# A change to a kernel

A Trainium2 kernel in raw Bass for eight cores. Each change is traced through the code before it is run; then its result is given, and at the end why.

## The inputs

From the reference program:

~~~python
kernel_name = 'mk_conv_seq_d2_conv_nchw64_r2_8c1685'
~~~

The reference program's inputs, by name, type and shape, before any split over the cores:

~~~text
x: float32 [32, 32, 32, 32]
L0_conv_pe_g: float32 [32]
L0_conv_pe_b: float32 [32]
L0_conv_norm1_g: float32 [2, 32]
L0_conv_norm1_b: float32 [2, 32]
L0_conv_qkv_w: float32 [2, 32, 96]
L0_conv_qkv_b: float32 [2, 96]
L0_conv_proj_w: float32 [2, 32, 32]
L0_conv_proj_b: float32 [2, 32]
L0_conv_rpb: float32 [2, 225, 8]
L0_conv_norm2_g: float32 [2, 32]
L0_conv_norm2_b: float32 [2, 32]
L0_conv_fc1_w: float32 [2, 32, 64]
L0_conv_fc1_b: float32 [2, 64]
L0_conv_fc2_w: float32 [2, 64, 32]
L0_conv_fc2_b: float32 [2, 32]
L1_conv_Wg: float32 [16, 32]
L1_conv_bg: float32 [16]
L1_conv_Wz: float32 [32, 16]
L1_conv_bz: float32 [32]
~~~

## The kernel

This version passes the check below. Parts that the changes do not touch are left out, as marked.

~~~python
from contextlib import ExitStack
import numpy as np
import concourse.bass as bass
from concourse import mybir
F32 = mybir.dt.float32
F32R = mybir.dt.float32r
ACT = mybir.ActivationFunctionType
ALU = mybir.AluOpType
AX_X = mybir.AxisListType.X
P = 128
CORES = 8
C, SIDE = 32, 32
QUAD = P // C
IMGS = QUAD
TOK = SIDE * SIDE
WS, SHIFT, NH = 8, 4, 8
HD = C // NH
WTOK = WS * WS
# ... lines 19 to 22 left out
HALF = 512
HALVES = TOK // HALF
UNITS0 = (SIDE // WS) * (SIDE // (2 * WS))
GCOL = 32
EXP_AND_LN, GELU = 6, 10
def shape_constants():
# ... lines 29 to 46 left out
    ind = np.zeros((P, 4, 2, WTOK), f)
# ... lines 48 to 63 left out
    cls = np.zeros((P, 2, WTOK), f)
    off = np.zeros((P, 3, WTOK), f)
# ... lines 66 to 81 left out
    at, spans = 0, {}
# ... lines 83 to 89 left out
def lay_out(w):
# ... lines 91 to 95 left out
        for name, key, at in (("n1g", "norm1_g", 0), ("n1b", "norm1_b", 0), ("n2g", "norm2_g", 0), ("n2b", "norm2_b", 0),
                              ("qb", "qkv_b", 0), ("kb", "qkv_b", C), ("vb", "qkv_b", 2 * C), ("pb", "proj_b", 0),
                              ("f2b", "fc2_b", 0), ("f1b0_", "fc1_b", 0), ("f1b1_", "fc1_b", C)):
# ... lines 99 to 113 left out
    table = w["rpb"].transpose(0, 2, 1)
# ... lines 115 to 118 left out
def build(nc, x, consts, spans, weights, places, biases, out):
    ctx = ExitStack()
    with ctx:
        def sb(name, shape, dt=F32, where=ctx):
            return where.enter_context(nc.sbuf_tensor(name, shape, dt))
        def sem(name):
            return ctx.enter_context(nc.semaphore(name))
        ps = ctx.enter_context(nc.psum_tensor("ps", [P, 8, HALF], F32))
        xa = sb("xa", [P, TOK])
        xb = sb("xb", [P, TOK])
        cst = sb("cst", [P, consts.shape[1]])
        def const(name):
            return cst[:, spans[name][0]:spans[name][1]]
        ident, centre = const("ident"), const("centre")
# ... lines 133 to 135 left out
        def v(name):
            return wts[:, places[name][0]:places[name][1]]
# ... lines 138 to 148 left out
        folds = sb("folds", [P, 2, 6])
        def fold(blk, c):
            return folds[:, blk, c:c + 1]
# ... lines 152 to 171 left out
        sq = sb("sq", [P, HALVES, HALF])
        lnv = sb("lnv", [P, HALVES, HALF])
# ... lines 174 to 179 left out
        cls = sb("cls", [P, P], F32R)
        off = sb("off", [P, 3, WTOK], F32R)
        ind = sb("ind", [P, 4, P], F32R)
        vx = sb("vx", [P, 2, 4, NH, 32])
        hn = sb("hn", [P, TOK])
        hs = sb("hs", [P, 3, P])
        q32 = sb("q32", [P, 2, 2, WTOK])
# ... lines 187 to 192 stand in the diff
        lden = sb("lden", [P, 4 * WTOK])
        rden = sb("rden", [P, 2, 4, WTOK])
        ots = sb("ots", [P, 2, 4, WTOK])
        s_const = sem("s_const")
        s_x = [sem(f"s_x{h}") for h in range(HALVES)]
        s_wts, s_rest, s_bm, s_biask = (
            sem("s_wts"), sem("s_rest"), sem("s_bm"), [sem(f"s_biask{b}") for b in range(2)])
# ... lines 200 to 206 stand in the diff
            for n in "cen al sq var ln rstd norm aff f1 gelu half f2 mres".split()]
        (a_hs, a_qk, a_v, a_q32, a_k32, a_qm, a_kb, a_qx, a_vx, a_mx, a_red, a_mt, a_mxx, a_s, a_exp,
         a_pv, a_nd, a_den, a_ld, a_rden, a_ots, a_pr, a_res, a_kbd) = [sem("a_" + n) for n in (
             "hs qk v q32 k32 qm kb qx vx mx red mt mxx s exp pv nd den ld rden ots pr res kbd".split())]
        (n_hi, n_lo, n_mx, n_red, n_m8, n_mt, n_cr, n_g, n_gv, n_s, n_exp, n_pv, n_y, n_z, n_nd, n_rcp, n_tmp,
         n_res, n_zero) = [sem("n_" + n) for n in (
             "hi lo mx red m8 mt cr g gv s exp pv y z nd rcp tmp res zero".split())]
        n_ops = [sem(f"n_ops{i}") for i in range(QUAD)]
        n_c = [sem(f"n_c{u}") for u in range(HALVES * IMGS)]
        n_first = [sem(f"n_first{n}") for n in range(2)]
        n_xq = [sem(f"n_xq{u}") for u in range(HALVES * IMGS)]
        n_out = [sem(f"n_out{n}") for n in range(2)]
        def after(eng, signal, count):
            if count > 0:
                eng.wait_ge(signal, count)
# ... lines 222 to 224 left out
        share = const("share")
        def half_cols(t, h):
            return t[:, h * HALF:(h + 1) * HALF]
        def turned(h):
            first = h * HALF + SHIFT * SIDE
# ... lines 230 to 233 left out
        def quarter(n, h, j):
            return (h * HALF + j * P + (SHIFT * SIDE if n == 4 else 0)) % TOK
        def centred(pe, n, h, src):
            for j in range(QUAD):
                at = quarter(n, h, j)
                for i in range(QUAD):
                    r = slice(C * i, C * i + C)
                    mm = nc.tensor.matmul(centres[C * j:C * j + C, i], centre[r, r], src[r, at:at + P], start=True, stop=True)
            mm.then_inc(s_cen[h], 1)
        def variances(pe, n, h):
            pe.wait_ge(s_sq[h], n + 1)
            for i in range(QUAD):
                for j in range(QUAD):
                    r = slice(C * j, C * j + C)
# ... lines 248 to 253 stand in the diff
            nc.tensor.matmul(aligned(h), centre, half_cols(xa, h), start=True, stop=True).then_inc(s_al[h], 1)
        def keep_clock(bank, n):
            for _ in range(n):
                nc.tensor.matmul(ps[:, bank, 0:P], centre, centre, start=True, stop=True)
# ... lines 258 to 270 stand in the diff
            count = min(HALF, TOK - at)
            for first, to, size in ((at, 0, count), (0, count, HALF - count)):
                if size:
                    o = slice(h * HALF + to, h * HALF + to + size)
                    op = nc.vector.tensor_tensor(dst[:, o], src[:, first:first + size], rs[:, h, to:to + size], ALU.mult)
            op.then_inc(s_norm[h], 1)
        def embedded(dve, h):
            dve.wait_ge(s_al[h], 1)
            dve.wait_ge(s_rstd[h], 1)
            nc.vector.scalar_tensor_tensor(half_cols(xa, h), aligned(h), v("pe_g"), rs[:, h], ALU.mult, ALU.mult)\
                .then_inc(s_norm[h], 1)
            dve.wait_ge(s_norm[h], 1)
            nc.vector.tensor_scalar(half_cols(xa, h), half_cols(xa, h), v("pe_b"), None, ALU.add).then_inc(s_aff[h], 1)
        def table(number):
# ... lines 285 to 292 stand in the diff
                for f in range(2):
                    r, o = slice(C * i, C * i + C), C * ((i + f) % QUAD)
                    at = 3 * C + C * f
                    mm = nc.tensor.matmul(hidden(h, f)[o:o + C], level[r, blk, at:at + C], half_cols(hn, h)[r],
                                          start=True, stop=True)
            mm.then_inc(s_f1[h], 1)
        def gelu(act, blk, h, f):
            act.wait_ge(s_f1[h], blk + 1)
            nc.scalar.activation(ge[:, h, f, :], hidden(h, f), ACT.Gelu,
                                 bias=fold(blk, 4 + f)).then_inc(s_gelu[h], 1)
        def contract(pe, blk, h):
            pe.wait_ge(s_gelu[h], 2 * blk + 2)
            for first in range(2):
                for i in range(QUAD):
# ... lines 307 to 313 stand in the diff
                    mm.then_inc(s_half[h], 1)
                    pe.wait_ge(s_half[h], blk + 1)
            mm.then_inc(s_f2[h], 1)
        def mlp_residual(dve, blk, h):
            dve.wait_ge(s_f2[h], blk + 1)
            if blk == 1:
                for part in range(2):
                    at = (h * HALF + part * (HALF // 2) + SHIFT * SIDE) % TOK
                    pieces = [(at, 0, min(HALF // 2, TOK - at))]
                    if at + HALF // 2 > TOK:
# ... lines 324 to 335 stand in the diff
            op.then_inc(s_mres[h], 1)
        def strip(blk, it):
            if blk == 0:
                return [(0, WS, WS * it)]
            if it < SIDE // WS - 1:
                return [(0, WS, WS * it + SHIFT)]
            return [(0, SHIFT, SIDE - SHIFT), (SHIFT, SHIFT, 0)]
# ... lines 343 to 349 stand in the diff
            return u % UNITS0 == UNITS0 - 1
        po, pdn = ps[:, 1, 0:256], ps[:, 1, 256:512]
        def ppr(u):
            bank, at = (1, 0) if last_of_block(u) else (0, 3 * P)
# ... lines 354 to 363 left out
        def half_of(blk, u):
            return (u % UNITS0 // 2) // 2 if blk == 0 else min(u % UNITS0 // 2, 1)
# ... lines 366 to 383 stand in the diff
            def max_scores(u, b, at):
                t = TILES[at]
# ... lines 386 to 391 left out
                    if u == u0:
                        pe.wait_ge(a_kbd, blk + 1)
# ... lines 394 to 400 stand in the diff
                for w in range(2):
                    for i in range(IMGS):
# ... lines 403 to 408 stand in the diff
                    nc.tensor.matmul(o, keyhot[:], bst[:, blk], start=False, stop=False)
                    if kind is not None:
                        nc.tensor.matmul(o, cls[:], off[:, kind].unsqueeze(1).broadcast_to([P, NH, WTOK]),
                                         start=False, stop=False)
                    if i == 0:
# ... lines 414 to 419 stand in the diff
                after(pe, a_nd, u)
                after(pe, a_ld, u)
                for i in range(IMGS):
                    for e in range(2):
                        for g in range(4):
                            h = 2 * g + e
                            mm = nc.tensor.matmul(po[32 * g:32 * g + 32, WTOK * i:WTOK * i + WTOK], vx[:, b, i, h, :],
                                                  ex[:, b, i, WTOK * h:WTOK * h + WTOK], start=(e == 0), stop=(e == 1))
                mm.then_inc(a_pv, 1)
            def denominators(u, b):
                pe.wait_ge(a_nd, u + 1)
                nc.tensor.matmul(pdn, const("shift"), nd[:, b].rearrange("p i n -> p (i n)"),
                                 start=True, stop=True).then_inc(a_den, 1)
            def project(u, b, valued):
                pe.wait_ge(a_ots, u + 1)
                pe.wait_ge(a_vx, valued)
                if not last_of_block(u):
                    after(pe, a_res, u)
                for w in range(2):
                    for i in range(IMGS):
# ... lines 440 to 497 stand in the diff
            def queries(u, b):
                act.wait_ge(a_qk, u + 1)
                after(act, a_qm, u - 1)
                after(act, a_qx, u - 1)
                nc.scalar.activation(q32[:, b], pq, ACT.Identity, bias=fold(blk, 0)).then_inc(a_q32, 1)
            def keys(u, b):
                after(act, a_s, 4 * u - 4)
                after(act, a_kb, 2 * u - 2)
                if u == u0 + 2:
                    act.wait_ge(a_kbd, blk + 1)
                nc.scalar.activation(k32[:, b], pk, ACT.Identity, bias=fold(blk, 1)).then_inc(a_k32, 1)
            def max_queries(u, b):
                act.wait_ge(a_q32, u + 1)
                after(act, a_mx, 4 * u - 4)
                for a in range(2):
                    for j in range(2):
                        r = slice(64 * a + C * j, 64 * a + C * j + C)
                        op = nc.scalar.activation(pairs(qm, b, a)[r, :, j], q32[r, b], ACT.Copy)
                op.then_inc(a_qm, 1)
            def exps(u, b, i):
                after(act, a_pv, u - 1)
                act.wait_ge(a_s, 4 * u + i + 1)
                nc.scalar.activation(ex[:, b, i, :], ps[:, EXP_BANKS[i], :], ACT.Exp).then_inc(a_exp, 1)
            def values(u, b):
# ... lines 522 to 532 left out
                op.then_inc(a_vx, 1)
            def sums_copy(u, b):
                act.wait_ge(a_pv, u + 1)
                after(act, a_ots, u - 1)
                nc.scalar.activation(nd[:, b].rearrange("p i n -> p (i n)"), po, ACT.Copy).then_inc(a_nd, 1)
            def invert_sums(u, b):
                act.wait_ge(a_den, u + 1)
                after(act, a_rden, u)
                nc.scalar.activation(lden[:], pdn, ACT.Ln).then_inc(a_ld, 1)
                act.wait_ge(a_ld, u + 1)
                after(act, a_ots, u - 1)
                nc.scalar.activation(rden[:, b].rearrange("p i n -> p (i n)"), lden[:], ACT.Exp, scale=-1.0)\
                    .then_inc(a_rden, 1)
            queries(u0, 0)
            keys(u0, 0)
# ... lines 548 to 583 stand in the diff
            end = u0 + n
            def spread(u, b):
                dve.wait_ge(a_q32, u + 1)
                after(dve, a_s, 4 * u - 4)
                nc.vector.tensor_tensor(
                    qx[:, b], q32[:, b].unsqueeze(2).broadcast_to([P, 2, NH, WTOK]),
                    head8.unsqueeze(1).unsqueeze(3).broadcast_to([P, 2, NH, WTOK]), ALU.mult).then_inc(a_qx, 1)
# ... lines 591 to 606 left out
            def maxima(u, b, at):
                t = TILES[at]
                dve.wait_ge(a_mx, 4 * u + at + 1)
                nc.vector.tensor_reduce(mneg[:, b, NH * t:NH * t + NH],
                                        ps[:, 2 + at % 2, :].rearrange("p (h m) -> p h m", h=NH), AX_X, ALU.max,
# ... lines 612 to 622 stand in the diff
                it, b = divmod(u - u0, 2)
                dve.wait_ge(a_pr, u + 1)
                for w in range(2):
                    window = ppr(u)[:, w, :].rearrange("p (r s) -> p r s", s=WS)
                    for r, count, y in strip(blk, it):
                        at = rows[:, y:y + count, 16 * b + 8 * w:16 * b + 8 * w + 8]
# ... lines 629 to 663 stand in the diff
            blk = u0 // n
            def stage(u, it, keyed):
# ... lines 666 to 676 left out
            def spread(u, b, staged):
                pool.wait_ge(a_k32, u + 1)
                after(pool, a_mx, 4 * u - 4)
                pool.wait_ge(a_hs, staged)
# ... lines 681 to 713 left out
        def settle(dve, op):
            set_steps[0] += 1
            op.then_inc(s_set, 1)
            dve.wait_ge(s_set, set_steps[0])
        def pool_settle(pool, op):
            pool_steps[0] += 1
# ... lines 720 to 730 stand in the diff
                fold_product(blk, c, v(f"rq{blk}")[0:C, c * C:(c + 1) * C], v(f"n1b{blk}")[0:C])
            for f in range(2):
                mm = fold_product(blk, 4 + f, v(f"r1{blk}")[0:C, f * C:(f + 1) * C], v(f"n2b{blk}")[0:C])
# ... lines 734 to 740 stand in the diff
                nc.vector.tensor_scalar(wp[:, blk, j, :], pfold(blk)[:, 16:16 + C], const("jsel")[:, j:j + 1], None, ALU.mult)
            nc.vector.tensor_scalar(fold(blk, 0), pfold(blk)[:, 0:1], v(f"qb{blk}"), SCALE, ALU.add, ALU.mult)
            for c, name in ((1, "kb"), (2, "vb"), (4, "f1b0_"), (5, "f1b1_")):
                op = nc.vector.tensor_scalar(fold(blk, c), pfold(blk)[:, c:c + 1], v(f"{name}{blk}"), None, ALU.add)
# ... lines 745 to 751 stand in the diff
            for n, w in enumerate((wq, wk, wv)):
                op = nc.gpsimd.tensor_tensor(w[:, blk], level[:, blk, C * n:C * n + C].unsqueeze(1).broadcast_to([P, QUAD, C]),
                                             own, ALU.mult)
            op.then_inc(s_wset, 1)
        def gains(pool, blk):
# ... lines 757 to 759 left out
            nc.gpsimd.tensor_scalar(g[:, 3 * C:], v(f"r1{blk}"), v(f"n2g{blk}"), 0.0, ALU.mult, ALU.add).then_inc(s_gain, 1)
        def plevel(blk):
            return ps[:, 1, 256 * blk:256 * blk + 3 * C + HID]
        def level_tensor(pe):
            pe.wait_ge(s_gain, 2)
            for blk in range(2):
                mm = nc.tensor.matmul(plevel(blk), centre, gained[:, blk], start=True, stop=True)
            mm.then_inc(s_lvl, 1)
        def level_copies(act):
            act.wait_ge(s_lvl, 1)
            for blk in range(2):
                nc.scalar.activation(level[:, blk], plevel(blk), ACT.Copy).then_inc(s_level, 1)
# ... lines 772 to 789 left out
        def bias_masked(kind):
            to, plain = bmq[:, kind], byq[:, 1].rearrange("p (h m) -> p h m", h=NH)
# ... lines 792 to 795 left out
        def bias_high(act):
            act.wait_ge(s_byk, 64)
            nc.scalar.activation(bst[:], byk[:], ACT.Copy).then_inc(s_byhi, 1)
        def bias_low(dve):
            dve.wait_ge(s_byhi, 1)
            nc.vector.tensor_tensor(bst[64:P], byk[64:P], bst[64:P].bitcast(F32), ALU.subtract).then_inc(s_bst, 1)
# ... lines 802 to 804 left out
        def bias_rows_plain(sp):
            sp.wait_ge(s_byr, 1)
            for a in range(2):
                other = slice(64 - 64 * a, 128 - 64 * a)
                for b in range(2):
                    to = kbx[other].rearrange("p b (w a) h m -> p b a w (h m)", a=2)[:, b, a]
                    sp.dma_start(to.bitcast(F32), byr[other].unsqueeze(1).broadcast_to([64, 2, NH * WTOK]).bitcast(F32))\
                        .then_inc(s_bk0, 16)
        def bias_rows(sp, b, ws, kind):
            for a in range(2):
                other = slice(64 - 64 * a, 128 - 64 * a)
                to = kbx[other].rearrange("p b (w a) h m -> p b a w (h m)", a=2)[:, b, a, ws]
                biases_of = bmq[other, kind].rearrange("p h m -> p (h m)").unsqueeze(1)\
                    .broadcast_to([64, ws.stop - ws.start, NH * WTOK])
                sp.dma_start(to.bitcast(F32), biases_of.bitcast(F32)).then_inc(s_biask[b], 16)
# ... lines 820 to 827 left out
        def split(dve, h):
# ... lines 829 to 847 left out
        py = ps[:, 6, :]
# ... lines 849 to 866 left out
        def nl_tensor(pe):
            def max_scores(m):
                i, s = divmod(m, 2 * BLOCKS)
                if s == 0:
                    pe.wait_ge(n_ops[i], OPERANDS)
                if m in (AHEAD, BLOCKS):
                    for signal in n_first:
                        pe.wait_ge(signal, 1 + m // BLOCKS)
                after(pe, n_red, m - 2)
                scores(ps[:, m % 3, :], lop[0:P - 1], rop[0:P - 1], i, *block_and_half(m)).then_inc(n_mx, 1)
# ... lines 877 to 884 left out
            def values(i):
                pe.wait_ge(n_cr, 2 * i + 1)
                for m in range(BLOCKS):
                    mm = nc.tensor.matmul(pg[:, m, :], lop[:, i, m * P:(m + 1) * P], gw[:], start=True, stop=True)
                mm.then_inc(n_g, 1)
            def exp_scores(e):
                u, nb = divmod(e, BLOCKS)
                if nb == 0:
                    pe.wait_ge(n_c[u], 16)
                after(pe, n_exp, e - 2)
                scores(ps[:, 3 + e % 3, :], lop, rop, u // 2, nb, u % 2).then_inc(n_s, 1)
# ... lines 896 to 955 left out
            def invert_sums(u, part):
                at = part * P // 2
                if part == 0:
                    dve.wait_ge(n_nd, u + 1)
                    after(dve, n_tmp, u - 1)
                nc.vector.reciprocal(rcp[:, u % 2, at:at + P // 2], nd2[:, u % 2, P + at:P + at + P // 2])\
                    .then_inc(n_rcp, 1)
# ... lines 963 to 1078 left out
        FOLDED = 4
        @block.sync
        def _(sp):
            sp.dma_start(cst[:, 0:FIRST_CONSTS], consts[:, 0:FIRST_CONSTS]).then_inc(s_const, 16)
            sp.dma_start(wts[:], weights).then_inc(s_wts, 16)
            sp.dma_start(cst[:, FIRST_CONSTS:], consts[:, FIRST_CONSTS:]).then_inc(s_rest, 16)
# ... lines 1085 to 1091 left out
            sp.wait_ge(a_mx, 4 * UNITS0)
# ... lines 1093 to 1102 left out
            for n in range(2):
                sp.wait_ge(n_out[n], 16 * QUAD * PARTS // 2)
        @block.gpsimd
        def _(pool):
# ... lines 1107 to 1112 left out
            pool.wait_ge(s_rest, 16)
            weights_pool(pool, 0)
            def between(u):
# ... lines 1116 to 1122 left out
                pool.wait_ge(a_kb, 2 * UNITS0)
                pool.wait_ge(a_hs, UNITS0)
                pool.wait_ge(a_ots, u - 1)
                for n, kind in enumerate(((PLAIN, RIGHT), (BELOW, BOTH))[u - (UNITS0 - 2)]):
                    bias_masked(kind).then_inc(p_mask, 1)
                    pool.wait_ge(p_mask, 2 * (u - (UNITS0 - 2)) + n + 1)
            att_pool(pool, 0, UNITS0, xb, 1, between)
            pool.wait_ge(a_ots, UNITS0)
            value_weights(pool)
            pool.wait_ge(s_gw, 1)
            def rows_beside(u):
                tile, i = ((lop, 1.0), (rop, 0.0))[u % 2], u // 2
                if i < IMGS:
                    pool.wait_ge(a_kb, 2 * min(UNITS0 + u + 3, 2 * UNITS0))
                    pool.wait_ge(a_hs, min(UNITS0 + u + 4, 2 * UNITS0))
                    pool.wait_ge(a_ots, UNITS0 + max(u - 1, 0))
                    nc.gpsimd.memset(tile[0][3 * C:P, i].bitcast(F32), tile[1]).then_inc(n_zero, 1)
                    pool.wait_ge(n_zero, u + 1)
            att_pool(pool, UNITS0, UNITS0, xa, 3, rows_beside)
            nl_pool(pool)
# ... lines 1143 to 1149 stand in the diff
            variances(pe, 0, 0)
            centred_aligned(pe, 0)
# ... lines 1152 to 1182 stand in the diff
            att_tensor(pe, 0, UNITS0, 2, first_scores, xa)
# ... lines 1184 to 1202 stand in the diff
            variances(pe, 4, 1)
            pe.wait_ge(s_ln[1], 5)
            expand(pe, 1, 1)
            pe.wait_ge(n_zero, 2 * IMGS)
# ... lines 1207 to 1215 left out
        def _(act):
            x_q = x.rearrange("i c h w -> (i c) (h w)")
            for h in range(HALVES):
                act.dma_start(half_cols(xa, h), x_q[:, h * HALF:(h + 1) * HALF]).then_inc(s_x[h], 16)
            for r in range(2):
# ... lines 1221 to 1258 stand in the diff
            table(GELU)
            for f in range(2):
                gelu(act, 1, 1, f)
            table(EXP_AND_LN)
            for h in range(HALVES):
                act.wait_ge(s_mres[h], 2)
            nl_scalar(act)
        @block.vector
# ... lines 1267 to 1295 stand in the diff
                maxima_ahead(m)
            mlp_residual(dve, 1, 1)
            rest()
# ... lines 1299 to 1320 left out
~~~

## The check

Each version is built for the chip and then run in the instruction-level simulator with its race detector on. The run must end, and the outputs must be finite and agree with the reference within bounds. A version can fail by a data race, a semaphore race, a deadlock, NaN or inf, wrong values, a read of memory that it has not written, or a refusal by the build. The simulator fills memory that was never written with NaN and refuses most reads of bytes that still belong to an earlier tile.

## Change 1, to the kernel above

~~~diff
--- before.py
+++ after.py
@@ -187,6 +187,7 @@
         k32 = sb("k32", [P, 2, 2, WTOK])
         mxx = sb("mxx", [P, 2, NH, WTOK], F32R)
         mneg = sb("mneg", [P, 2, 32])
+        mrow = sb("mrow", [P, 32])
         ex = sb("ex", [P, 2, 4, HALF])
         e3 = ex[:].rearrange("p b t n -> p (b t) n")
         nd = sb("nd", [P, 2, 4, WTOK])
@@ -200,7 +201,7 @@
         p_set, p_mask, s_onehot, s_ind, s_gw, s_bq0, s_bk0 = [sem(n) for n in (
             "p_set", "p_mask", "s_onehot", "s_ind", "s_gw", "s_bq0", "s_bk0")]
         s_byk, s_byhi, s_bst = sem("s_byk"), sem("s_byhi"), sem("s_bst")
-        s_foldmm, s_fold, s_set = sem("s_foldmm"), sem("s_fold"), sem("s_set")
+        s_foldmm, s_fold, s_set, s_pair = sem("s_foldmm"), sem("s_fold"), sem("s_set"), sem("s_pair")
         s_wset, s_gain, s_lvl, s_level, s_byr = [sem(n) for n in "s_wset s_gain s_lvl s_level s_byr".split()]
         (s_cen, s_al, s_sq, s_var, s_ln, s_rstd, s_norm, s_aff, s_f1, s_gelu, s_half, s_f2, s_mres) = [
             [sem(f"s_{n}{h}") for h in range(HALVES)]
@@ -248,6 +249,43 @@
                     mm = nc.tensor.matmul(spreads[C * i:C * i + C, j], share[r], sq[r, h, i * P:(i + 1) * P],
                                           start=True, stop=True)
             mm.then_inc(s_var[h], 1)
+        def two_banks(at):
+            return ps[:, 2:4, at:at + 2 * P].rearrange("p b (c t) -> p c b t", c=2)
+        pair_steps = [0]
+        def between_pairs(pe, mm):
+            pair_steps[0] += 1
+            mm.then_inc(s_pair, 1)
+            pe.wait_ge(s_pair, pair_steps[0])
+        def centred_pairs(pe, n, h, src):
+            for c in range(2):
+                for j in range(QUAD):
+                    at = quarter(n, h, j)
+                    for i in (2 * c, 2 * c + 1):
+                        r = slice(C * i, C * i + C)
+                        mm = nc.tensor.matmul(ps[C * j:C * j + C, 2 + i % 2, P * c:P * c + P], centre[r, r], src[r, at:at + P],
+                                              start=True, stop=True)
+                if c == 0:
+                    between_pairs(pe, mm)
+            mm.then_inc(s_cen[h], 1)
+        def variances_pairs(pe, n, h):
+            pe.wait_ge(s_sq[h], n + 1)
+            for c in range(2):
+                for i in range(QUAD):
+                    for j in (2 * c, 2 * c + 1):
+                        r = slice(C * j, C * j + C)
+                        mm = nc.tensor.matmul(ps[C * i:C * i + C, 2 + j % 2, 2 * P + P * c:2 * P + P * c + P], share[r],
+                                              sq[r, h, i * P:(i + 1) * P], start=True, stop=True)
+                if c == 0:
+                    between_pairs(pe, mm)
+            mm.then_inc(s_var[h], 1)
+        def squares_pairs(act, n, h):
+            act.wait_ge(s_cen[h], n + 1)
+            nc.scalar.activation(sq[:, h].rearrange("p (c b t) -> p c b t", c=2, b=2), two_banks(0), ACT.Square)\
+                .then_inc(s_sq[h], 1)
+        def logs_pairs(act, n, h):
+            act.wait_ge(s_var[h], n + 1)
+            nc.scalar.activation(lnv[:, h].rearrange("p (c b t) -> p c b t", c=2, b=2), two_banks(2 * P), ACT.Ln,
+                                 bias=const("eps")).then_inc(s_ln[h], 1)
         def aligned(h):
             return ps[:, 2 + h, :]
         def centred_aligned(pe, h):
@@ -258,13 +296,17 @@
         def squares(act, n, h):
             act.wait_ge(s_cen[h], n + 1)
             nc.scalar.activation(sq[:, h].rearrange("p (i t) -> p i t", i=QUAD), centres, ACT.Square).then_inc(s_sq[h], 1)
-        def deviations(act, n, h):
+        def logs(act, n, h):
             act.wait_ge(s_var[h], n + 1)
             nc.scalar.activation(lnv[:, h].rearrange("p (j t) -> p j t", j=QUAD), spreads, ACT.Ln,
                                  bias=const("eps")).then_inc(s_ln[h], 1)
+        def reciprocals(act, n, h):
             act.wait_ge(s_ln[h], n + 1)
             after(act, s_norm[h], n)
             nc.scalar.activation(rs[:, h], lnv[:, h], ACT.Exp, scale=-0.5).then_inc(s_rstd[h], 1)
+        def deviations(act, n, h):
+            logs(act, n, h)
+            reciprocals(act, n, h)
         def normalised(dve, n, h, src, dst):
             dve.wait_ge(s_rstd[h], n + 1)
             at = quarter(n, h, 0)
@@ -285,8 +327,9 @@
             nc.scalar.add_instruction(mybir.InstLoadActFuncSet(name=nc.get_next_instruction_name(), act_func_set_id=number))
         def hidden(h, f):
             return ps[:, (2, 4)[h] + f, :]
-        def folded(h):
-            return ps[:, (2, 6)[h]:(4, 8)[h], 0:HALF // 2]
+        def folded(blk, h):
+            first = 2 if h == 0 or blk == 0 else 6
+            return ps[:, first:first + 2, 0:HALF // 2]
         def expand(pe, blk, h):
             pe.wait_ge(s_norm[h], 2 * blk + 3)
             for i in range(QUAD):
@@ -307,7 +350,7 @@
                     for part in range(2):
                         f = (first + part) % 2
                         g = C * ((i + f) % QUAD)
-                        mm = nc.tensor.matmul(folded(h)[C * i:C * i + C, part], v(f"r2{blk}")[g:g + C, C * f:C * f + C],
+                        mm = nc.tensor.matmul(folded(blk, h)[C * i:C * i + C, part], v(f"r2{blk}")[g:g + C, C * f:C * f + C],
                                               ge[g:g + C, h, f, part * (HALF // 2):(part + 1) * (HALF // 2)],
                                               start=(first == 0), stop=(first == 1))
                 if first == 0:
@@ -324,12 +367,12 @@
                         pieces.append((0, TOK - at, at + HALF // 2 - TOK))
                     for first, to, size in pieces:
                         own = xb[:, first:first + size]
-                        op = nc.vector.scalar_tensor_tensor(own, folded(h)[:, part, to:to + size], v("f2b1"), own, ALU.add, ALU.add)
+                        op = nc.vector.scalar_tensor_tensor(own, folded(blk, h)[:, part, to:to + size], v("f2b1"), own, ALU.add, ALU.add)
                 op.then_inc(s_mres[h], 1)
                 return
             for part in range(2):
                 o = slice(h * HALF + part * (HALF // 2), h * HALF + (part + 1) * (HALF // 2))
-                bank, from_rows, to_rows = [t.rearrange("p (y x) -> p y x", x=SIDE) for t in (folded(h)[:, part], xa[:, o], xb[:, o])]
+                bank, from_rows, to_rows = [t.rearrange("p (y x) -> p y x", x=SIDE) for t in (folded(blk, h)[:, part], xa[:, o], xb[:, o])]
                 for x0, x1, tx in ((SHIFT, SIDE, 0), (0, SHIFT, SIDE - SHIFT)):
                     op = nc.vector.scalar_tensor_tensor(to_rows[:, :, tx:tx + x1 - x0], bank[:, :, x0:x1], v("f2b0"),
                                                         from_rows[:, :, x0:x1], ALU.add, ALU.add)
@@ -343,7 +386,8 @@
         pq = ps[:, 0, 0:P].rearrange("p (w n) -> p w n", w=2)
         pvv = ps[:, 0, P:2 * P].rearrange("p (i g e d) -> p i g e d", i=IMGS, e=2, d=HD)
         pk = ps[:, 0, 2 * P:3 * P].rearrange("p (w n) -> p w n", w=2)
-        mrow = ps[:, 3, 0:32]
+        def turned_rows(u):
+            return mrow[:] if last_of_block(u) else ps[:, 3, 0:32]
         EXP_BANKS = (4, 5, 6, 7)
         TILES = (0, 2, 1, 3)
         def last_of_block(u):
@@ -366,18 +410,21 @@
         def att_tensor(pe, u0, n, mlp, ahead, src):
             blk = u0 // n
             end = u0 + n
+            late_tokens = u0 + 2 if blk == 1 else None
             def values(u, b, keyed):
                 pe.wait_ge(a_hs, u + 1)
                 pe.wait_ge(a_k32, keyed)
                 after(pe, a_vx, u)
+                if u == end - 1:
+                    pe.wait_ge(a_res, u - 2)
                 nc.tensor.matmul(ps[:, 0, P:2 * P], hs[:, u % 3, :], wv[:, blk].rearrange("p i c -> p (i c)"),
                                  start=True, stop=True).then_inc(a_v, 1)
             def queries_keys(u, b):
                 pe.wait_ge(a_hs, u + 1)
                 after(pe, a_k32, u)
                 after(pe, a_qx, u0 + 1 if u == u0 + 1 else 0)
-                after(pe, a_vx, u - 1 if u > u0 + 1 else u)
-                after(pe, a_res, u - 4)
+                after(pe, a_vx, u if u <= u0 + 1 or u == late_tokens else u - 1)
+                after(pe, a_res, u - 3 if u == end - 1 else u - 4)
                 nc.tensor.matmul(ps[:, 0, 0:P], wq[:, blk].rearrange("p i c -> p (i c)"), hs[:, u % 3, :], start=True, stop=True)
                 nc.tensor.matmul(ps[:, 0, 2 * P:3 * P], wk[:, blk].rearrange("p i c -> p (i c)"), hs[:, u % 3, :],
                                  start=True, stop=True).then_inc(a_qk, 1)
@@ -394,7 +441,7 @@
                 after(pe, a_red, 4 * u + at - 1)
                 nc.tensor.matmul(ps[:, 2 + at % 2, :], qm[:, b, t].rearrange("p j n -> p (j n)"),
                                  kbx[:, b, t].rearrange("p h m -> p (h m)"), start=True, stop=True).then_inc(a_mx, 1)
-            def exp_scores(u, b):
+            def exp_scores(u, b, within):
                 pe.wait_ge(a_k32, u + 1)
                 pe.wait_ge(a_qx, u + 1)
                 after(pe, a_exp, 4 * u)
@@ -403,6 +450,7 @@
                         r = slice(C * i, C * i + C)
                         nc.tensor.matmul(ps[WTOK * w:WTOK * w + WTOK, EXP_BANKS[i], :], k32[r, b, w],
                                          qx[r, b, w].rearrange("p h n -> p (h n)"), start=True, stop=False)
+                within(0)
                 kind = masked_kind(u)
                 for i in range(IMGS):
                     o = ps[:, EXP_BANKS[i], :]
@@ -414,6 +462,8 @@
                         pe.wait_ge(a_mxx, u + 1)
                     nc.tensor.matmul(o, ind[:, i], mxx[:, b].rearrange("p h n -> p (h n)"),
                                      start=False, stop=True).then_inc(a_s, 1)
+                    if i == 1:
+                        within(1)
             def sums(u, b):
                 pe.wait_ge(a_exp, 4 * u + 4)
                 pe.wait_ge(a_vx, u + 1)
@@ -440,58 +490,81 @@
                         mm = nc.tensor.matmul(ppr(u)[C * i:C * i + C, w, :], wp[:, blk, w, :], ots[:, b, i, :],
                                               start=True, stop=True)
                 mm.then_inc(a_pr, 1)
+            def first_half_norm(part):
+                if part == 0:
+                    pe.wait_ge(a_res, u0 + n // 2)
+                    pe.wait_ge(a_mxx, end - 1)
+                    centred_pairs(pe, mlp, 0, src)
+                else:
+                    variances_pairs(pe, mlp, 0)
+            def second_half_norm(part):
+                if part == 0:
+                    pe.wait_ge(s_mres[1], 1)
+                    centred_pairs(pe, 3, 1, xb)
+                else:
+                    variances_pairs(pe, 3, 1)
             values(u0, 0, u0)
             queries_keys(u0, 0)
             ahead(0)
-            queries_keys(u0 + 1, 1)
             if blk == 0:
                 pe.wait_ge(s_bk0, 64)
-            for at in range(4):
-                max_scores(u0, 0, at)
-                if at == 1:
-                    ahead(1)
+            max_scores(u0, 0, 0)
+            max_scores(u0, 0, 1)
+            ahead(1)
+            max_scores(u0, 0, 2)
+            max_scores(u0, 0, 3)
+            queries_keys(u0 + 1, 1)
             ahead(2)
             for u in range(u0, end):
                 b = u % 2
+                late = u >= end - 3
+                waiting = late_tokens is not None and u == u0
+                if u == end - 2:
+                    exp_scores(u, b, first_half_norm)
+                elif waiting:
+                    exp_scores(u, b, second_half_norm)
+                else:
+                    exp_scores(u, b, lambda part: None)
+                if late:
+                    project(u - 2, b, u + 1)
                 if u == end - 1:
                     denominators(u - 1, 1 - b)
+                    contract(pe, blk, 0)
+                    sums(u, b)
+                    break
+                if u == end - 2:
                     pe.wait_ge(s_ln[0], mlp + 1)
-                exp_scores(u, b)
-                if u + 1 < end:
-                    max_scores(u + 1, 1 - b, 0)
-                    max_scores(u + 1, 1 - b, 1)
-                else:
+                if waiting:
+                    pe.wait_ge(s_ln[1], 4)
+                max_scores(u + 1, 1 - b, 0)
+                max_scores(u + 1, 1 - b, 1)
+                if u + 2 < end and not waiting:
+                    queries_keys(u + 2, b)
+                max_scores(u + 1, 1 - b, 2)
+                if u > u0:
+                    denominators(u - 1, 1 - b)
+                values(u + 1, 1 - b, u + 2 if waiting else min(u + 3, end))
+                max_scores(u + 1, 1 - b, 3)
+                if blk == 0 and u == u0:
+                    pe.wait_ge(s_fold, FOLDED)
+                sums(u, b)
+                if waiting:
+                    queries_keys(u + 2, b)
+                if u - 2 >= u0 and not late:
+                    project(u - 2, b, min(u + 2, end))
+                if u == end - 2:
                     pe.wait_ge(a_red, 4 * end)
                     expand(pe, blk, 0)
-                if u + 2 < end:
-                    queries_keys(u + 2, b)
-                if u + 1 < end:
-                    max_scores(u + 1, 1 - b, 2)
-                    if u > u0:
-                        denominators(u - 1, 1 - b)
-                    if u == end - 2:
-                        pe.wait_ge(a_exp, 4 * u + 4)
-                        pe.wait_ge(a_res, u0 + n // 2)
-                        centred(pe, mlp, 0, src)
-                    values(u + 1, 1 - b, min(u + 3, end))
-                    if u == end - 2:
-                        variances(pe, mlp, 0)
-                    max_scores(u + 1, 1 - b, 3)
-                sums(u, b)
-                if u - 2 >= u0:
-                    project(u - 2, b, min(u + 2, end))
+            if blk == 0:
+                pe.wait_ge(s_mres[0], 1)
+                centred(pe, 3, 0, xb)
             denominators(end - 1, 1)
+            if blk == 0:
+                variances(pe, 3, 0)
             project(end - 2, 0, end)
-            keep_clock(7, 4)
-            contract(pe, blk, 0)
-            keep_clock(7, 3)
-            pe.wait_ge(s_mres[0], blk + 1)
-            if blk == 0:
-                centred(pe, 3, 0, xb)
             project(end - 1, 1, end)
             if blk == 0:
-                variances(pe, 3, 0)
-            keep_clock(3, 2)
+                keep_clock(3, 2)
         def att_scalar(act, u0, n, mlp, ahead):
             blk = u0 // n
             end = u0 + n
@@ -548,36 +621,53 @@
             max_queries(u0, 0)
             ahead(0)
             values(u0, 0)
+            ahead(1)
             queries(u0 + 1, 1)
             keys(u0 + 1, 1)
             max_queries(u0 + 1, 1)
-            ahead(1)
+            def staged(u, b):
+                queries(u, b)
+                keys(u, b)
             for u in range(u0, end):
                 b = u % 2
-                if u == end - 1:
+                waiting = blk == 1 and u == u0
+                if u == end - 2:
+                    squares_pairs(act, mlp, 0)
+                if waiting:
+                    squares_pairs(act, 3, 1)
+                for i in range(IMGS):
+                    if i == 2 and u == end - 2:
+                        logs_pairs(act, mlp, 0)
+                    if i == 2 and waiting:
+                        logs_pairs(act, 3, 1)
+                    exps(u, b, i)
+                if u == end - 2:
+                    reciprocals(act, mlp, 0)
+                if waiting:
+                    reciprocals(act, 3, 1)
+                if u + 2 < end and not waiting:
+                    staged(u + 2, b)
+                if u > u0:
                     invert_sums(u - 1, 1 - b)
-                for i in range(IMGS):
-                    exps(u, b, i)
-                if u + 2 < end:
-                    queries(u + 2, b)
-                    keys(u + 2, b)
-                if u == end - 2:
-                    squares(act, mlp, 0)
-                if u0 < u < end - 1:
-                    invert_sums(u - 1, 1 - b)
-                if u == end - 2:
-                    deviations(act, mlp, 0)
                 if u + 1 < end:
                     values(u + 1, 1 - b)
-                if u + 2 < end:
+                if u + 2 < end and not waiting:
                     max_queries(u + 2, b)
-                if u == end - 1:
+                if u == end - 2:
                     table(GELU)
                 sums_copy(u, b)
-            for f in range(2):
-                gelu(act, blk, 0, f)
-            table(EXP_AND_LN)
+                if waiting:
+                    staged(u + 2, b)
+                    max_queries(u + 2, b)
+                if u == end - 2:
+                    for f in range(2):
+                        gelu(act, blk, 0, f)
+                    table(EXP_AND_LN)
+            if blk == 0:
+                squares(act, 3, 0)
             invert_sums(end - 1, 1)
+            if blk == 0:
+                deviations(act, 3, 0)
         def att_vector(dve, u0, n, tokens, mlp, ahead):
             rows = tokens[:].rearrange("p (y x) -> p y x", x=SIDE)
             blk = u0 // n
@@ -612,11 +702,11 @@
                                         negate=True).then_inc(a_red, 1)
             def max_spread(u, b):
                 dve.wait_ge(a_red, 4 * u + 4)
-                nc.vector.transpose(mrow, mneg[:, b]).then_inc(a_mt, 1)
+                nc.vector.transpose(turned_rows(u), mneg[:, b]).then_inc(a_mt, 1)
                 dve.wait_ge(a_mt, u + 1)
                 after(dve, a_s, 4 * u - 4)
                 nc.vector.tensor_tensor(mxx[:, b].rearrange("p h (s n) -> p (h s) n", s=2),
-                                        mrow.unsqueeze(1).broadcast_to([P, 2 * NH, 32]),
+                                        turned_rows(u).unsqueeze(1).broadcast_to([P, 2 * NH, 32]),
                                         const("hsel").unsqueeze(2).broadcast_to([P, 2 * NH, 32]),
                                         ALU.mult).then_inc(a_mxx, 1)
             def residual(u):
@@ -629,35 +719,37 @@
                         op = nc.vector.scalar_tensor_tensor(at, window[:, r:r + count], fold(blk, 3), at,
                                                             ALU.add, ALU.add)
                 op.then_inc(a_res, 1)
-            ahead(0)
             first_keys(u0)
             first_queries(u0)
-            ahead(3)
+            ahead(0)
             for at in range(4):
                 maxima(u0, 0, at)
-                if at == 1:
-                    ahead(4)
+            max_spread(u0, 0)
             ahead(1)
-            max_spread(u0, 0)
-            ahead(2)
             for u in range(u0, end):
                 b = u % 2
-                if u == end - 1:
-                    normalised(dve, mlp, 0, tokens, hn)
-                if u - 3 >= u0:
+                if u0 <= u - 3 and u < end - 2:
                     residual(u - 3)
                 if u + 1 < end:
                     spread(u + 1, 1 - b)
+                if u >= end - 3:
+                    residual(u - 2)
+                if u + 1 < end:
                     for at in range(4):
+                        if u == end - 2 and at == 3:
+                            normalised(dve, mlp, 0, tokens, hn)
                         maxima(u + 1, 1 - b, at)
+                        if u == u0 and at == 0:
+                            ahead(2)
                     max_spread(u + 1, 1 - b)
-            residual(end - 3)
-            residual(end - 2)
             mlp_residual(dve, blk, 0)
+            if blk == 1:
+                split(dve, 0)
             dve.wait_ge(a_rden, end)
             dve.wait_ge(a_nd, end)
             dve.wait_ge(a_ots, end - 1)
             nc.vector.tensor_tensor(ots[:, 1], nd[:, 1], rden[:, 1], ALU.mult).then_inc(a_ots, 1)
+            residual(end - 2)
             residual(end - 1)
         def att_pool(pool, u0, n, normed, norm, between):
             rows = normed[:].rearrange("p (y x) -> p y x", x=SIDE)
@@ -720,11 +812,13 @@
             op.then_inc(p_set, 1)
             pool.wait_ge(p_set, pool_steps[0])
         def pfold(blk):
-            return ps[:, 2, 64 * blk:64 * blk + 64]
+            return ps[:, 3, 64 * blk:64 * blk + 64]
         def fold_product(blk, to, w, vector):
             for i in range(QUAD):
                 mm = nc.tensor.matmul(pfold(blk)[C * i:C * i + C, to:to + 1], w, vector, start=True, stop=True)
             return mm
+        def pvalue(blk):
+            return ps[:, 1, 200 + 256 * blk:201 + 256 * blk]
         def fold_tensor(blk):
             nc.tensor.matmul(pfold(blk)[:, 16:16 + C], const("sel")[0:C, :], v(f"rp{blk}")[0:C, :], start=True, stop=True)
             for c in range(3):
@@ -734,7 +828,10 @@
             mm.then_inc(s_foldmm, 1)
         def fold_values(pe, blk):
             pe.wait_ge(s_fold, 2)
-            fold_product(blk, 8, v(f"rp{blk}")[0:C, :], folds[0:C, blk, 2:3]).then_inc(s_foldmm, 1)
+            for i in range(QUAD):
+                mm = nc.tensor.matmul(pvalue(blk)[C * i:C * i + C], v(f"rp{blk}")[0:C, :], folds[0:C, blk, 2:3],
+                                      start=True, stop=True)
+            mm.then_inc(s_foldmm, 1)
         def fold_vector(dve, blk):
             dve.wait_ge(s_foldmm, 2)
             for j in range(2):
@@ -745,7 +842,7 @@
             op.then_inc(s_fold, 1)
         def fold_last(dve, blk):
             dve.wait_ge(s_foldmm, 4)
-            nc.vector.tensor_scalar(fold(blk, 3), pfold(blk)[:, 8:9], v(f"pb{blk}"), None, ALU.add).then_inc(s_fold, 1)
+            nc.vector.tensor_scalar(fold(blk, 3), pvalue(blk), v(f"pb{blk}"), None, ALU.add).then_inc(s_fold, 1)
         def weights_pool(pool, blk):
             own = img4.unsqueeze(2).broadcast_to([P, QUAD, C])
             pool.wait_ge(s_level, blk + 1)
@@ -1143,7 +1240,7 @@
         @block.tensor
         def _(pe):
             pe.wait_ge(s_const, CONST_LOADED)
-            keep_clock(1, 8)
+            keep_clock(1, 2)
             pe.wait_ge(s_x[0], 16)
             centred(pe, 0, 0, xa)
             keep_clock(1, 1)
@@ -1152,31 +1249,32 @@
             pe.wait_ge(s_x[1], 16)
             pe.wait_ge(s_ln[0], 1)
             centred(pe, 0, 1, xa)
-            keep_clock(1, 1)
+            level_tensor(pe)
+            pe.wait_ge(s_rest, 16)
+            for blk in range(2):
+                fold_tensor(blk)
+            pe.wait_ge(s_aff[0], 1)
+            pe.wait_ge(s_sq[1], 1)
+            centred(pe, 1, 0, xa)
+            keep_clock(2, 1)
+            variances(pe, 1, 0)
+            pe.wait_ge(s_ln[0], 2)
             variances(pe, 0, 1)
+            pe.wait_ge(s_fold, 2)
             centred_aligned(pe, 1)
-            level_tensor(pe)
-            pe.wait_ge(s_aff[0], 1)
-            pe.wait_ge(s_ln[1], 1)
-            centred(pe, 1, 0, xa)
-            pe.wait_ge(s_rest, 16)
-            fold_tensor(0)
-            variances(pe, 1, 0)
-            fold_tensor(1)
-            pe.wait_ge(s_aff[1], 1)
-            pe.wait_ge(s_ln[0], 2)
-            centred(pe, 1, 1, xa)
+            pe.wait_ge(s_level, 2)
             pe.wait_ge(s_wset, 1)
             def first_scores(step):
                 if step == 0:
-                    variances(pe, 1, 1)
+                    pe.wait_ge(s_aff[1], 1)
+                    pe.wait_ge(s_ln[1], 1)
+                    centred(pe, 1, 1, xa)
                     for blk in range(2):
                         fold_values(pe, blk)
-                    pe.wait_ge(s_level, 2)
-                    keep_clock(1, 3)
                     pe.wait_ge(s_onehot, 1)
-                    pe.wait_ge(s_fold, FOLDED)
-                elif step == 2:
+                elif step == 1:
+                    variances(pe, 1, 1)
+                else:
                     pe.wait_ge(s_ind, 1)
                     pe.wait_ge(s_bst, 1)
                     pe.wait_ge(s_ln[1], 2)
@@ -1184,19 +1282,17 @@
             pe.wait_ge(a_res, UNITS0)
             pe.wait_ge(s_ln[0], 4)
             centred(pe, 2, 1, xa)
-            variances(pe, 2, 1)
             pe.wait_ge(s_wset, 2)
             def second_half(step):
                 if step == 0:
+                    variances(pe, 2, 1)
+                    keep_clock(3, 3)
+                elif step == 1:
                     pe.wait_ge(s_ln[1], 3)
                     expand(pe, 0, 1)
-                elif step == 1:
+                else:
+                    pe.wait_ge(a_mxx, UNITS0 + 1)
                     contract(pe, 0, 1)
-                else:
-                    pe.wait_ge(s_mres[1], 1)
-                    centred(pe, 3, 1, xb)
-                    variances(pe, 3, 1)
-                    pe.wait_ge(s_ln[1], 4)
             att_tensor(pe, UNITS0, UNITS0, 4, second_half, xb)
             pe.wait_ge(a_res, 2 * UNITS0)
             centred(pe, 4, 1, xb)
@@ -1221,38 +1317,34 @@
                 act.dma_start(byq[64 * r:64 * r + 64, 0], biases[0, 0]).then_inc(s_bq0, 16)
             table(EXP_AND_LN)
             act.wait_ge(s_const, CONST_LOADED)
-            for h in range(HALVES):
-                squares(act, 0, h)
-                deviations(act, 0, h)
+            squares(act, 0, 0)
+            deviations(act, 0, 0)
+            squares(act, 0, 1)
+            level_copies(act)
             squares(act, 1, 0)
-            level_copies(act)
             deviations(act, 1, 0)
-            squares(act, 1, 1)
-            deviations(act, 1, 1)
+            deviations(act, 0, 1)
+            act.wait_ge(s_rest, 16)
+            bias_high(act)
+            nc.scalar.activation(ind[:], const("ind").rearrange("p (t n) -> p t n", t=4), ACT.Copy).then_inc(s_ind, 1)
             act.wait_ge(s_fold, 1)
             act.wait_ge(s_onehot, 1)
             def first_constants(step):
-                if step:
-                    return
-                act.wait_ge(s_rest, 16)
-                bias_high(act)
-                nc.scalar.activation(ind[:], const("ind").rearrange("p (t n) -> p t n", t=4), ACT.Copy).then_inc(s_ind, 1)
-                nc.scalar.activation(cls[:], const("cls"), ACT.Copy)
-                nc.scalar.activation(off[:], const("off").rearrange("p (t n) -> p t n", t=3), ACT.Copy)
+                if step == 0:
+                    squares(act, 1, 1)
+                    nc.scalar.activation(cls[:], const("cls"), ACT.Copy)
+                    nc.scalar.activation(off[:], const("off").rearrange("p (t n) -> p t n", t=3), ACT.Copy)
+                    deviations(act, 1, 1)
             att_scalar(act, 0, UNITS0, 2, first_constants)
-            squares(act, 3, 0)
-            deviations(act, 3, 0)
             squares(act, 2, 1)
-            deviations(act, 2, 1)
             def second_half(step):
                 if step == 0:
+                    deviations(act, 2, 1)
+                else:
                     table(GELU)
                     for f in range(2):
                         gelu(act, 0, 1, f)
                     table(EXP_AND_LN)
-                else:
-                    squares(act, 3, 1)
-                    deviations(act, 3, 1)
             att_scalar(act, UNITS0, UNITS0, 4, second_half)
             squares(act, 4, 1)
             deviations(act, 4, 1)
@@ -1267,29 +1359,28 @@
         def _(dve):
             attention_onehots(dve)
             dve.wait_ge(s_wts, 16)
-            for h in range(HALVES):
-                embedded(dve, h)
+            embedded(dve, 0)
             dve.wait_ge(s_rest, 16)
-            normalised(dve, 1, 0, xa, xb)
             for blk in range(2):
                 fold_vector(dve, blk)
-            normalised(dve, 1, 1, xa, xb)
+            normalised(dve, 1, 0, xa, xb)
+            embedded(dve, 1)
+            bias_low(dve)
             def first_folds(step):
-                if step == 4:
-                    bias_low(dve)
-                elif step == 3:
+                if step == 1:
+                    normalised(dve, 1, 1, xa, xb)
                     for blk in range(2):
                         fold_last(dve, blk)
             att_vector(dve, 0, UNITS0, xa, 2, first_folds)
             normalised(dve, 3, 0, xb, xa)
-            normalised(dve, 2, 1, xa, hn)
             def second_half(step):
-                if step == 1:
+                if step == 0:
+                    normalised(dve, 2, 1, xa, hn)
+                elif step == 1:
                     mlp_residual(dve, 0, 1)
-                elif step == 2:
+                else:
                     normalised(dve, 3, 1, xb, xa)
             att_vector(dve, UNITS0, UNITS0, xb, 4, second_half)
-            split(dve, 0)
             normalised(dve, 4, 1, xb, hn)
             maxima_ahead, rest = nl_vector(dve)
             for m in range(AHEAD - 1):
~~~

### Trace

1. Hunks in order.
   - New SBUF `mrow` [128,32], semaphore `s_pair`.
   - New `centred_pairs`, `variances_pairs`, `squares_pairs`, `logs_pairs` on banks 2 and 3; `deviations` split into `logs` and `reciprocals`.
   - `folded(blk, h)`: only (1,1) keeps banks 6 and 7.
   - `turned_rows(u)`: SBUF for the last unit of a block, otherwise bank 3.
   - `att_tensor`: new waits in `values` and `queries_keys`, `within` callbacks, earlier `project`, `expand` and `contract`, fewer `keep_clock`.
   - `att_scalar`: norms inside the exps, GELU in iteration end-2, staging delayed when `waiting`.
   - `att_vector`: residuals moved, `ahead` renumbered, `split(dve, 0)` earlier.
   - `pfold` moves from bank 2 to 3; `pvalue` in bank 1, columns 200 and 456.
   - Engine prologues reordered.

2. Pair layout. With c=0, images 0 and 1 go to banks 2 and 3, columns 0:128; with c=1, images 2 and 3 go to columns 128:256. Could two row tiles meet in one bank? Inside one c each bank has one row tile, and `pe.wait_ge(s_pair, pair_steps[0])` completes c=0 first; matmuls complete in order. The view "p b (c t) -> p c b t" gives block 2c+b, which is image i (or quarter j for variances), matching `sq` and `lnv`. This closes.

3. First-half norm, block 0, u=6. `within(0)` waits a_res>=4 and a_mxx>=7. DVE residuals: u=3,4,5 do 0,1,2; then u=5,6,7 do 3,4,5; the tail does 6,7: eight in all. Residual(3) runs in DVE iteration 5, before maxima(6). a_mxx=7 means unit 6's bank 3 rows were consumed. ACT `squares_pairs` follows sums_copy(5); `within(1)` waits s_sq; `logs_pairs` comes after exps 0 and 1, whose a_s increments precede `within(1)`. Max_scores(7,0) waits s_ln[0]>=3. No cycle and no bank overlap.

4. Unit 7's maxima and the MLP. DVE runs `normalised(dve, mlp, 0, tokens, hn)` before maxima 3; its s_rstd comes from `reciprocals` right after exps(6). PE waits a_red>=32, then expands into banks 2 and 3. Would `max_spread(7)` collide there? It uses `mrow[:]`, written by the transpose and read after a_mt>=8. Gelu precedes contract by `s_gelu`, and contract(0,0) writes banks 2 and 3 with no DVE reader left. This closes.

5. Bank 0. Project: PE iterations 2,3,4 do units 0,1,2; late iterations 5,6,7 do 3,4,5; the tail does 6,7. Project(3) waits a_vx>=6 and a_res>=3. Queries_keys(7) waits a_res>=4, so residual(3) no longer reads the bank. Project(4) waits a_vx>=7, which on ACT follows staged(7). Values(7) waits a_res>=5, which is residual(4), placed before maxima(7). Project(5) waits a_vx>=8 and a_res>=5. Each reader is ordered, and each awaited residual's project is already issued.

6. Tail, block 0. ACT: sums_copy(7), squares(3,0), invert_sums(7), deviations(3,0). PE: sums(7), wait s_mres[0]>=1, centred(3,0), denominators(7), variances(3,0), project(6), project(7). DVE: mlp_residual, ots(7), residual(6), residual(7). Centred precedes denominators as squares precedes invert_sums, so there is no circle. Project(7) in bank 1 waits a_ots>=8, after the ACT read of `pdn`. `keep_clock(3, 2)` follows the s_mres wait.

7. Prologue, block 0. Fold_tensor writes bank 3 while embedded(0) reads bank 2. `keep_clock(2, 1)` follows s_aff[0]>=1. Centred_aligned(1) overwrites `pfold` after s_fold>=2. `pvalue` misses the level columns 0:160 and 256:416, and its matmuls come after s_level>=2. Does sums(0) overwrite `pvalue` too early? `pe.wait_ge(s_fold, FOLDED)` stands before it. Variances(0,1) uses sq[:,1], untouched by squares(1,0), and waits s_ln[0]>=2. Max_scores(0,1) enters bank 3 after s_aff[1]. ACT waits for s_var[1]>=2 before values(0), while PE reaches variances(1,1) after two max_scores needing no value result. `bias_high` is earlier and needs s_byk=64; the issuing lines are left out.

8. Block 1 prologue. Step 0: variances(2,1), `keep_clock(3, 3)` before max_scores. Step 1: expand(0,1) into banks 4 and 5 after s_ln[1]>=3; s_norm[1]=3 comes from DVE step 0. Step 2: contract(0,1) into banks 2 and 3 after a_mxx>=9. ACT runs gelu before queries(9), and DVE runs mlp_residual(0,1) after max_spread(8). The new banks are free.

9. Block 1, u=8. `within(0)` waits s_mres[1]>=1, so the residual has left banks 2 and 3. Max_scores(9,0) waits s_ln[1]>=4. ACT skips staging until sums_copy(8); PE issues queries_keys(10) after sums(8); values(9) waits a_k32>=10 only. Queries_keys(10) waits a_vx>=10, met by ACT values(9), which precedes sums_copy(8).
   Is there a circle through Pool? Unit 10 lies in half 1, so stage(10) needs normalised(3,1), now after maxima(9,0). Maxima(9,0) needs keys that Pool's `spread` for unit 9 writes. If stage(10) preceded spread(9) on Pool, this would deadlock. The Pool loop's order is left out; `rows_beside` only shows that by its first call spreads through 10 and stages through 11 have been issued. The point stays open, not a shown fault.

10. `split(dve, 0)` now precedes ots(15) and residuals 14 and 15. It formerly ran before mlp_residual(1,1), so it cannot need tokens 0:128. The last strips touch rows 28 to 31 and 0 to 3, outside tokens 128:640. PE's block 1 wait on s_mres[0] is gone. If `rest()` splits half 1 directly after mlp_residual(1,1), the split function must order itself after that residual; its body and `rest()` are left out. PE's following centred(4,1) waits a_res>=16, after mlp_residual(1,0) on the DVE.

11. Counts. s_ln, s_var, s_sq and s_cen still rise once per norm and half in order n=0..4. `reciprocals` waits s_norm[h]>=n: (4,0) sees 4 from normalised(3,0), and (3,1) sees 3. `mrow` adds 128 bytes per partition. ACT reads of two PSUM banks and the DVE transpose into SBUF are legal operands.

12. Weighing. No printed line gives a race, an unwritten read or a wrong layout. The riskiest new access is the pair norm in banks 2 and 3 during exp_scores, closed by `pe.wait_ge(a_mxx, end - 1)` and the s_ln waits before max_scores. The main remaining danger is deadlock from Pool's hidden staging order in block 1. The forecast is a pass.

Verdict before the run: it passes the check (chance of passing: 64 in 100).

### Result

The version passed the check. It also gave the right result on a Trainium2 chip.

## Why change 1 passed

A near version failed with a data race:

~~~text
PsumBankConflict: PSUM bank conflict (core 0): PE WRITE(ps) and the earlier DVE READ(ps) both use PSUM bank 2, partitions 0-31, and nothing orders them: the earlier instruction is DVE instruction #84 and engine PE is only synchronized with DVE instructions through #83.
Prior Instruction I-4291 : DVE TensorReduce wait:S[a_mx]>=27 out=[dt.float32@mneg_set+8:[[64, 128], [1, 8]]] in=[dt.float32@ps_set+1024:[[4096, 128], [64, 8], [1, 64]]] op=AluOpType.max axis=AxisListType.X negate=True  update:S[a_red]++1
[cut]
~~~

From that version to this one:

~~~diff
--- before.py
+++ after.py
@@ -494,4 +494,5 @@
                 if part == 0:
                     pe.wait_ge(a_res, u0 + n // 2)
+                    pe.wait_ge(a_mxx, end - 1)
                     centred_pairs(pe, mlp, 0, src)
                 else:
~~~

The easiest place to break was `within(0)` in `exp_scores(6)`. There `centred_pairs` writes banks 2 and 3, which block 0's score maxima for unit 6 still read. The last score matmul, `max_scores(6, 0, 3)`, passed `after(pe, a_red, 4 * u + at - 1)`, that is a_red>=26, which covers maxima 0 and 1 only.

The near version's message shows the gap. The reduce waits a_mx>=27 = 4*6+2+1, so it is unit 6's maximum at=2. Its input at ps+1024 is bank 2, and its increment would be the 27th of `a_red`. PE is synchronized only through the instruction before it. The printed part of the message does not name the PE write, but the code leaves one candidate: between `max_scores(6, 0, 3)` and the `a_mxx` wait in `exp_scores(6)`, only `centred_pairs` writes bank 2. The loop's own `pe.wait_ge(a_mxx, u + 1)` comes after `within(0)`, too late.

The differing line, `pe.wait_ge(a_mxx, end - 1)`, waits for 7. `max_spread(6)` raises that count only after `dve.wait_ge(a_red, 4 * u + 4)`, a_red>=28, and after its bank 3 rows are read. Both banks are then free. The later `max_scores(7, ...)` matmuls wait for s_ln[0]>=3. The deciding rule is the skill page's: two engines on one PSUM bank and quadrant must be ordered. The counts come from the code.

The trace in hindsight. The forecast was right. Step 3 decided it, with a_mxx>=7 in `within(0)`, and step 12 named that line. It spoke of unit 6's bank 3 rows; the run's conflict was in bank 2, on the at=2 maximum, which the same wait covers. The result settles, for the simulator and the chip run, the doubt left open in step 9: Pool's staging of unit 10 does not deadlock. Steps 7, 9 and 10 rested partly on left-out lines: the issue of the `s_byk` loads, Pool's loop order, and the bodies of `split` and `rest()`. Step 10's claim about tokens 0:128 was inferred from the old order.

To carry over. When a new matmul group is moved into PSUM banks that a two-bank rotation of scores still uses, check that PE has waited for the last reader of each bank. The rotation's own waits stop one or two reads short, and a wait placed after the new group does not protect it.
